# A change to a kernel

A Trainium2 kernel in raw Bass. Each change is traced through the code before it is run; then its result is given, and at the end why.

## The inputs

The reference program's inputs, by name, type and shape:

~~~text
L0_attn_x: float32 [8, 512, 128]
L0_attn_Wq: float32 [128, 1024]
L0_attn_Wk: float32 [128, 1024]
L0_attn_Wv: float32 [128, 1024]
L0_attn_Wo: float32 [1024, 128]
L0_attn_rel_emb: float32 [32, 16]
L0_ffn_gate_w: float32 [2, 128]
L0_ffn_w1: float32 [2, 128, 512]
L0_ffn_b1: float32 [2, 512]
L0_ffn_w2: float32 [2, 512, 128]
L0_ffn_b2: float32 [2, 128]
L0_ffn_sw1: float32 [128, 512]
L0_ffn_sb1: float32 [512]
L0_ffn_sw2: float32 [512, 128]
L0_ffn_sb2: float32 [128]
L0_c: float32 [8, 128]
L0_wmod: float32 [128, 768]
~~~

## The kernel

This version passes the check below. Parts that the changes do not touch are left out, as marked.

~~~python
from contextlib import ExitStack
import numpy as np
import concourse.bass as bass
from concourse import mybir
F32 = mybir.dt.float32
F16 = mybir.dt.float16
BF16 = mybir.dt.bfloat16
ALU = mybir.AluOpType
ACT = mybir.ActivationFunctionType
AXX = mybir.AxisListType.X
P = 128
B, S, D = 8, 512, 128
H, DK = 16, 64
TPB = S // P
TILES = B * TPB
PAIRS = H // 2
ITERS = B * PAIRS
RING = 3
UNROLL = 6
LOOPS = (ITERS - 4) // UNROLL
HID, EXPERTS = 512, 3
HC = HID // P
CHUNKS = EXPERTS * HC
EPS = 1e-5
# ... lines 25 to 29 left out
M_SCALE = 32.0
# ... lines 31 to 65 left out
def adaln_program(nc, ins, consts, out):
    x_d = ins["L0_attn_x"].rearrange("b s d -> (b s) d").rearrange("(t p) d -> p t d", p=P)
    out_d = out.rearrange("b s d -> (b s) d").rearrange("(t p) d -> p t d", p=P)
    bias_scratch = nc.dram_tensor("bias_scratch", (P, H, OFFS), F32, kind="Internal").ap()
    ctx = ExitStack()
    with ctx:
        ctx.enter_context(nc.allow_non_contiguous_dma(reason="small transposed vectors"))
        def sb(name, shape, dt=F32):
            return ctx.enter_context(nc.sbuf_tensor(name, shape, dt))
        def sem(name):
            return ctx.enter_context(nc.semaphore(name))
        bank = [ctx.enter_context(nc.psum_tensor(f"bank{i}", [P, 512], F32)) for i in range(8)]
        x = sb("x", [P, TILES * D])
        hT_hi = sb("hT_hi", [P, B * S], F16)
        hT_lo = sb("hT_lo", [P, B * S], F16)
# ... lines 81 to 83 left out
        attn_T = w_raw[:, 0:B * S]
        k_lo = sb("k_lo", [P, H * S], F16)
        exp_bias = sb("exp_bias", [P, H * BAND])
        pair_hi = sb("pair_hi", [P, 2 * S], F16)
        pair_lo = sb("pair_lo", [P, 2 * S], F16)
        q_hilo = sb("q_hilo", [P, RING * 2 * S], F16)
# ... lines 90 to 94 left out
        probs = sb("probs", [P, 2 * TPB * S])
# ... lines 96 to 100 left out
        ctxT = sb("ctxT", [P, S])
        ctxT_lo = sb("ctxT_lo", [P, S], F16)
        attn_part = sb("attn_part", [P, S])
        ident = sb("ident_sb", [P, P])
# ... lines 105 to 117 left out
        wmod = sb("wmod", [P, 6 * D])
        mod = sb("mod", [P, 6 * B])
        gates = sb("gates", [P, 2 * 4 * B])
        b1T = sb("b1T", [P, CHUNKS])
        b2T = sb("b2T", [P, EXPERTS + 2])
        b2g = sb("b2g", [P, B])
# ... lines 124 to 126 left out
        gate_lo = sb("gate_lo", [P, 2 * P], F16)
        stats = sb("stats", [P, TILES * 6])
        mean_var = sb("mean_var", [P, TILES * 2])
# ... lines 130 to 142 stand in the diff
         stored) = map(sem, ("consts_in", "x_in", "small_in", "attn_w_in", "ffn_w_in", "wmod_in", "bias_out",
                             "bias_in", "far_in", "spread_a", "spread_b", "stored"))
        mrow_in = [sem("mrow_in0"), sem("mrow_in1")]
        setup_dve = sem("setup_dve")
        setup_act = sem("setup_act")
        setup_pe = sem("setup_pe")
        w_hi_done, w_lo_done = sem("w_hi_done"), sem("w_lo_done")
        fills = sem("fills")
        far_rows = sem("far_rows")
        ln = [{k: sem(f"ln{ph}_{k}") for k in ("stats", "aggr", "eps", "rstd", "xn", "xT", "h32", "hi", "lo")}
              for ph in range(2)]
        (proj_done, scores_done, tops_done, top_done, topT_done, mrow_done, qkv_hi, qkv_lo, exp_done, band_done,
         lo_dve, lo_pool, pv_done, recip_done, norm_done, ctxT_done, ctx_out, ctx_lo, wo_done, wout_read,
# ... lines 156 to 162 stand in the diff
        block = ctx.enter_context(nc.Block())
        def st_bank(kt):
            return bank[kt % 2]
        def s_bank(t):
            return bank[2 + t % 2]
        PV, PROJ, TURN, WOUT = bank[4], bank[5], bank[6], bank[7]
        def slot(ring, hh):
            return (2 * ring + hh) * S
        def attention(eng, iteration):
            iteration(0, 0)
            iteration(1, 1)
            with eng.Fori(0, LOOPS) as j:
                for u in range(UNROLL):
# ... lines 176 to 181 stand in the diff
            (WQ, 1024, ins["L0_attn_Wq"]), (WK, 1024, ins["L0_attn_Wk"]), (WV, 1024, ins["L0_attn_Wv"]),
            (WO, 1024, ins["L0_attn_Wo"].rearrange("(g p) n -> p g n", p=P)),
            (W1, 1024, ins["L0_ffn_w1"].rearrange("e d h -> d e h")),
# ... lines 185 to 197 left out
        def w_view(o, n, src):
            t = w_raw[:, o:o + n]
            return t if len(src.shape) == 2 else t.rearrange("p (g n) -> p g n", n=src.shape[-1])
        @block.sync
        def _(sp):
            sp.dma_start(x[:, :].rearrange("p (t d) -> p t d", d=D), x_d).then_inc(x_in, 16)
            for o, n, src in w_pieces[:ATTN_PIECES]:
                sp.dma_start(w_view(o, n, src), src).then_inc(attn_w_in, 16)
            for o, n, src in w_pieces[ATTN_PIECES:]:
                sp.dma_start(w_view(o, n, src), src).then_inc(ffn_w_in, 16)
            sp.wait_ge(setup_act, 3)
            sp.dma_start(bias_scratch.rearrange("p h m -> h p m"),
                         eb_row[:, :].unsqueeze(1).to_broadcast([H, P, OFFS])).then_inc(bias_out, 16)
            sp.wait_ge(bias_out, 16)
            toeplitz = bass.AP(tensor=bias_scratch.tensor, offset=bias_scratch.offset + P - 1,
                               ap=[[H * OFFS - 1, P], [OFFS, H], [1, BAND]])
            sp.dma_start(exp_bias[:, :].rearrange("p (h c) -> p h c", h=H), toeplitz).then_inc(bias_in, 16)
            def max_row_in(n, ring, hh):
                sp.wait_ge(mrow_done, 2 * n + hh + 1)
# ... lines 217 to 219 left out
            def spread(dst, src, done):
                sp.dma_start(dst.rearrange("p (h c) -> p h c", h=2), src).then_inc(done, 16)
            def spread_q(n, ring):
                o = slot(ring, 0)
                sp.wait_ge(qkv_hi, 3 * n + 1)
                spread(q_hilo[0:DK, o:o + 2 * S], pair_hi[:, 0:S], spread_a)
                spread(q_ext[0:DK, o:o + 2 * S], pair_hi[:, 0:S], spread_b)
                sp.wait_ge(qkv_lo, 3 * n + 1)
                spread(q_hilo[DK:P, o:o + 2 * S], pair_lo[:, 0:S], spread_a)
            def spread_k(n, ring):
                o = slot(ring, 0)
                sp.wait_ge(qkv_hi, 3 * n + 2)
                spread(k_hihi[0:DK, o:o + 2 * S], pair_hi[:, S:2 * S], spread_a)
                spread(k_hihi[DK:P, o:o + 2 * S], pair_hi[:, S:2 * S], spread_a)
                sp.wait_ge(qkv_lo, 3 * n + 2)
                at = (((n + PAIRS) << 1) & (2 * PAIRS - 2)) << 9
                spread(k_lo[0:DK, bass.ds(at, 2 * S)], pair_lo[:, S:2 * S], spread_b)
            def iteration(it, i):
                max_row_in(it, i % RING, 1)
                if not is_at(it, ITERS - 2) and not is_at(it, ITERS - 1):
                    spread_q(it + 2, (i + 2) % RING)
                    spread_k(it + 2, (i + 2) % RING)
                if not is_at(it, ITERS - 1):
                    max_row_in(it + 1, (i + 1) % RING, 0)
            sp.wait_ge(far_in, 16 * 2 * RING)
            spread_q(0, 0)
            spread_k(0, 0)
            max_row_in(0, 0, 0)
# ... lines 248 to 260 stand in the diff
            pool.dma_start(cT[:, 0:B], ins["L0_c"].rearrange("b d -> d b")).then_inc(small_in, 16)
            pool.dma_start(rel[:, :], ins["L0_attn_rel_emb"]).then_inc(small_in, 16)
            pool.dma_start(relT[:, :], ins["L0_attn_rel_emb"].rearrange("n h -> h n")).then_inc(small_in, 16)
            pool.dma_start(rel_all[:, :].rearrange("p (n h) -> p n h", h=H),
                           bass.AP(tensor=ins["L0_attn_rel_emb"].tensor, offset=ins["L0_attn_rel_emb"].offset,
                                   ap=[[0, P], [H, BUCKETS], [1, H]])).then_inc(small_in, 16)
            pool.dma_start(wmod[:, :], ins["L0_wmod"]).then_inc(wmod_in, 16)
            pool.dma_start(b1T[:, 0:2 * HC].rearrange("p (e c) -> p e c", e=2),
                           ins["L0_ffn_b1"].rearrange("e (c p) -> p e c", p=P)).then_inc(small_in, 16)
            pool.dma_start(b1T[:, 2 * HC:3 * HC],
                           ins["L0_ffn_sb1"].rearrange("(c p) -> p c", p=P)).then_inc(small_in, 16)
            pool.dma_start(b2T[:, 0:2], ins["L0_ffn_b2"].rearrange("e p -> p e")).then_inc(small_in, 16)
            pool.dma_start(b2T[:, 2:3], ins["L0_ffn_sb2"].rearrange("(p o) -> p o", o=1)).then_inc(small_in, 16)
            pool.dma_start(gateT[:, :], ins["L0_ffn_gate_w"].rearrange("e p -> p e")).then_inc(small_in, 16)
# ... lines 275 to 292 stand in the diff
            def numerators(n, hh):
                g2 = ((n & (PAIRS - 1)) * 2 + hh) * BAND
                for kt in range(TPB):
                    q0, q1, c0 = band_of(kt)
                    o = (hh * TPB + kt) * S
                    pool.wait_ge(exp_done, 8 * n + 4 * hh + kt + 1)
                    at = ((g2 << kt) >> kt) + c0
                    pool.tensor_tensor(probs[:, o + q0:o + q1], probs[:, o + q0:o + q1],
                                       exp_bias[:, bass.ds(at, q1 - q0)], ALU.mult).then_inc(band_done, 1)
                    if kt in POOL_LO:
                        pool.wait_ge(band_done, 8 * n + 4 * hh + kt + 1)
                        pool.tensor_tensor(probs_lo[:, o:o + S], probs[:, o:o + S],
                                           probs[:, o:o + S].bitcast(BF16)[:, 1:2 * S:2],
                                           ALU.subtract).then_inc(lo_pool, 1)
            def context_lo(n):
                pool.wait_ge(ctx_out, n + 1)
                pool.tensor_tensor(ctxT_lo[:, :], ctxT[:, :], ctxT[:, :].bitcast(BF16)[:, 1:2 * S:2],
                                   ALU.subtract).then_inc(ctx_lo, 1)
            def add_pairs(m):
                y = attn_T[:, bass.ds(((m >> 2) & (B - 1)) * S, S)]
                pool.wait_ge(wout_read, m + 2)
                pool.wait_ge(summed, m + 1)
                pool.tensor_tensor(y, y, attn_part[:, :], ALU.add).then_inc(summed, 1)
            def iteration(it, i):
                if not is_at(it, 0) and not is_at(it, 1):
                    context_lo(it - 2)
                numerators(it, 0)
                numerators(it, 1)
                if i % 2 == 1 and not is_at(it, 1):
# ... lines 322 to 330 stand in the diff
            act.dma_start(onehot[:, :], consts["onehot"]).then_inc(consts_in, 16)
            act.dma_start(select[:, :], consts["select"]).then_inc(consts_in, 16)
            act.dma_start(rowmask[:, :], consts["rowmask"]).then_inc(consts_in, 16)
# ... lines 334 to 336 left out
            act.activation(cT[:, B:2 * B], cT[:, 0:B], ACT.Exp, scale=-1.0).then_inc(setup_act, 1)
            act.wait_ge(setup_pe, 1)
            act.activation(mod[:, :], PROJ[:, 0:6 * B], ACT.Copy).then_inc(setup_act, 1)
# ... lines 340 to 363 stand in the diff
            act.wait_ge(setup_dve, 12)
            act.activation(k_lo[DK:P, :].rearrange("p (a c) -> p a c", c=P),
                           far_tile[DK:P, :].unsqueeze(2).to_broadcast([DK, H * TPB, P]),
                           ACT.Copy).then_inc(far_rows, 1)
            def exponentials(n, hh, kts):
                for kt in kts:
                    if kt == 0 and not (isinstance(n, int) and n == 0):
                        act.wait_ge(pv_done, 2 * n - 1 + hh)
                    o = (hh * TPB + kt) * S
                    act.wait_ge(scores_done, 8 * n + 4 * hh + kt + 1)
                    act.activation(probs[:, o:o + S], st_bank(kt)[:, :], ACT.Exp).then_inc(exp_done, 1)
            def pair_hi_part(n, k):
# ... lines 376 to 379 left out
                act.activation(pair_hi[:, k * S:k * S + S], PROJ[:, :], ACT.Copy).then_inc(qkv_hi, 1)
            def v_hi_part(n, ring):
                act.wait_ge(proj_done, 3 * n + 3)
                o = ring * 2 * TPB * VP
                act.activation(v_hi[:, o:o + 2 * TPB * VP].rearrange("p (a c) -> p a c", c=VP)[:, :, 0:DK],
                               PROJ[:, :].rearrange("p (a c) -> p a c", c=DK), ACT.Copy).then_inc(qkv_hi, 1)
            def max_row_out(n, hh):
# ... lines 387 to 389 left out
                act.activation(max_row[:, hh * P:hh * P + P], TURN[0:TPB, 0:P], ACT.Copy,
                               scale=-1.0 / M_SCALE).then_inc(mrow_done, 1)
            def context_out(n):
                act.wait_ge(ctxT_done, n + 1)
                act.activation(ctxT[:, :], TURN[:, :], ACT.Copy).then_inc(ctx_out, 1)
            def attn_part_out(m):
                act.wait_ge(wo_done, 2 * m + 2)
                act.wait_ge(summed, m + 1)
                act.activation(attn_part[:, :], WOUT[:, :], ACT.Copy,
                               scale=gates[:, bass.ds((m >> 2) & (B - 1), 1)]).then_inc(wout_read, 1)
            def iteration(it, i):
                project, rate = not is_at(it, ITERS - 2) and not is_at(it, ITERS - 1), not is_at(it, ITERS - 1)
# ... lines 402 to 410 left out
                if i % 2 == 1 and not is_at(it, 1):
                    attn_part_out(it // 2 - 1 if isinstance(it, int) else (it >> 1) - 1)
# ... lines 413 to 416 left out
                if not is_at(it, 0):
# ... lines 418 to 420 left out
            v_hi_part(0, 0)
            max_row_out(0, 0)
            pair_hi_part(1, 0)
# ... lines 424 to 448 stand in the diff
            dve.reduce_max(rel_top[:, :], rel_all[:, :].rearrange("p (n h) -> p h n", h=H), AXX).then_inc(setup_dve, 1)
            dve.reduce_max(relT_ntop[:, :], relT[:, :], AXX).then_inc(setup_dve, 1)
            dve.wait_ge(setup_dve, 2)
            dve.tensor_scalar(relT_ntop[:, :], relT_ntop[:, :], -1.0, None, ALU.mult).then_inc(setup_dve, 1)
            dve.wait_ge(setup_act, 1)
            dve.tensor_scalar(cT[:, B:2 * B], cT[:, B:2 * B], 1.0, None, ALU.add).then_inc(setup_dve, 1)
            dve.wait_ge(setup_dve, 4)
            dve.reciprocal(cT[:, 2 * B:3 * B], cT[:, B:2 * B]).then_inc(setup_dve, 1)
            dve.wait_ge(setup_dve, 5)
            dve.tensor_tensor(cT[:, B:2 * B], cT[:, 0:B], cT[:, 2 * B:3 * B], ALU.mult).then_inc(setup_dve, 1)
            dve.wait_ge(setup_act, 2)
            dve.tensor_scalar(mod[:, B:2 * B], mod[:, B:2 * B], 1.0, None, ALU.add)
            dve.tensor_scalar(mod[:, 4 * B:5 * B], mod[:, 4 * B:5 * B], 1.0, None, ALU.add)
            for k, i in enumerate((2, 5)):
                raw = mod[:, i * B:i * B + B]
                o = k * 4 * B
                dve.tensor_scalar(gates[:, o + B:o + 2 * B], raw, -1.0, None, ALU.mult)
                dve.tensor_scalar(gates[:, o + 2 * B:o + 3 * B], raw, 0.0, 2.0, ALU.is_ge, ALU.mult)
                dve.drain()
                dve.tensor_tensor(gates[:, o + B:o + 2 * B], gates[:, o + B:o + 2 * B], raw, ALU.max)
                dve.tensor_scalar(gates[:, o + 2 * B:o + 3 * B], gates[:, o + 2 * B:o + 3 * B], -1.0, None, ALU.add)
                dve.drain()
                dve.tensor_scalar(gates[:, o + B:o + 2 * B], gates[:, o + B:o + 2 * B], 0.25, None, ALU.max)
                dve.drain()
# ... lines 473 to 491 stand in the diff
                dve.wait_ge(s["aggr"], TILES)
                dve.tensor_scalar(var_eps[:, :], mean_var[:, 1:2 * TILES:2], EPS, None, ALU.add).then_inc(s["eps"], 1)
                dve.wait_ge(s["rstd"], 1)
                with dve.Fori(0, B // 2) as j:
                    for par in range(2):
                        b = 2 * j + par
# ... lines 498 to 508 stand in the diff
                                  ALU.subtract).then_inc(w_lo_done, 1)
            dve.wait_ge(setup_pe, 3)
            dve.wait_ge(consts_in, 16 * 4)
            dve.tensor_tensor(far[:, 0:H], WOUT[:, 0:H], rel_top[:, :], ALU.subtract).then_inc(setup_dve, 1)
            dve.wait_ge(setup_dve, 8)
            dve.tensor_copy(far_hi[:, :], far[:, 0:H]).then_inc(setup_dve, 1)
            dve.wait_ge(setup_dve, 9)
            dve.tensor_tensor(far[:, H:2 * H], far[:, 0:H], far_hi[:, :], ALU.subtract).then_inc(wout_read, 1)
            dve.tensor_scalar(far[:, 2 * H:3 * H], far_hi[:, :], rowmask[:, 0:1], rowmask[:, 2:3],
                              ALU.mult, ALU.add).then_inc(setup_dve, 1)
            dve.wait_ge(setup_dve, 10)
            dve.scalar_tensor_tensor(far[:, 0:H], far[:, H:2 * H], rowmask[:, 1:2], far[:, 2 * H:3 * H],
                                     ALU.mult, ALU.add).then_inc(setup_dve, 1)
            dve.wait_ge(setup_dve, 11)
            dve.tensor_tensor(far_tile[:, :].rearrange("p (h j) -> p h j", j=TPB),
                              far[:, 0:H].unsqueeze(2).to_broadcast([P, H, TPB]),
                              rowmask[:, 3:3 + TPB].unsqueeze(1).to_broadcast([P, H, TPB]),
                              ALU.mult).then_inc(setup_dve, 1)
            dve.wait_ge(fills, 3)
            for e in range(2):
                sign = -1.0 if e == 0 else 1.0
                dve.tensor_scalar(ctx_n[:, e * P:e * P + P], ones[:, :], gateT[:, e:e + 1], sign, ALU.mult, ALU.mult)
# ... lines 531 to 538 left out
            dve.tensor_scalar(b2g[:, :], gates[:, 4 * B:5 * B], b2T[:, 4:5], None, ALU.mult).then_inc(setup_dve, 1)
            for k, (o, n, _) in enumerate(w_pieces[ATTN_PIECES:]):
                dve.wait_ge(w_hi_done, ATTN_PIECES + k + 1)
                dve.tensor_tensor(w_part(w_lo, o, n), w_source(o, n), w_part(w_hi, o, n),
                                  ALU.subtract).then_inc(w_lo_done, 1)
            def top(n, hh, t):
# ... lines 545 to 547 left out
                dve.reduce_max(row_max[:, hh * TPB + t:hh * TPB + t + 1], s_bank(t)[:, :], AXX).then_inc(top_done, 1)
            def lo(n, hh, kt):
# ... lines 550 to 553 left out
                dve.tensor_tensor(probs_lo[:, o:o + S], probs[:, o:o + S],
                                  probs[:, o:o + S].bitcast(BF16)[:, 1:2 * S:2], ALU.subtract).then_inc(lo_dve, 1)
            def pair_lo_part(n, k):
                dve.wait_ge(qkv_hi, 3 * n + k + 1)
                dve.tensor_tensor(pair_lo[:, k * S:k * S + S], PROJ[:, :], pair_hi[:, k * S:k * S + S],
                                  ALU.subtract).then_inc(qkv_lo, 1)
            def v_lo_part(n, ring):
                dve.wait_ge(qkv_hi, 3 * n + 3)
                o, ol = ring * 2 * TPB * VP, ring * 2 * TPB * DK
                dve.tensor_tensor(v_lo[:, ol:ol + 2 * TPB * DK].rearrange("p (a c) -> p a c", c=DK),
                                  PROJ[:, :].rearrange("p (a c) -> p a c", c=DK),
                                  v_hi[:, o:o + 2 * TPB * VP].rearrange("p (a c) -> p a c", c=VP)[:, :, 0:DK],
                                  ALU.subtract).then_inc(qkv_lo, 1)
            def normalise(n, hh):
                pvv = PV[:, 0:TPB * (DK + 1)].rearrange("p (t c) -> p t c", c=DK + 1)
                dve.wait_ge(pv_done, 2 * n + hh + 1)
# ... lines 570 to 573 left out
                dve.tensor_tensor(ctx_n[:, :].rearrange("p (t c) -> p t c", c=P)[:, :, hh * DK:hh * DK + DK],
                                  pvv[:, :, 0:DK], recip[:, :].unsqueeze(2).to_broadcast([P, TPB, DK]),
                                  ALU.mult).then_inc(norm_done, 1)
            def iteration(it, i):
# ... lines 578 to 584 left out
                if not is_at(it, 0):
# ... lines 586 to 588 left out
                for kt in DVE_LO:
                    lo(it, 0, kt)
# ... lines 591 to 598 left out
                if not is_at(it, 0):
                    normalise(it - 1, 1)
                for kt in DVE_LO:
                    lo(it, 1, kt)
# ... lines 603 to 605 left out
            for t in range(TPB):
                top(0, 0, t)
            pair_lo_part(1, 0)
# ... lines 609 to 637 stand in the diff
            pe.wait_ge(setup_dve, 6)
            for i in range(6):
                mm = pe.matmul(PROJ[:, i * B:i * B + B], wmod[:, i * D:i * D + D], cT[:, B:2 * B],
                               start=True, stop=True)
            mm.then_inc(setup_pe, 1)
# ... lines 643 to 650 stand in the diff
                        pe.wait_ge(s["h32"], 2 * j)
# ... lines 652 to 660 stand in the diff
                    pe.wait_ge(qkv_lo, 3 * n + count)
                h_hi, h_lo = hT_hi[:, bass.ds(b * S, S)], hT_lo[:, bass.ds(b * S, S)]
                pe.matmul(PROJ[:, :], w_hi[:, bass.ds(w + g * P, P)], h_hi, start=True, stop=False)
                pe.matmul(PROJ[:, :], w_lo[:, bass.ds(w + g * P, P)], h_hi, start=False, stop=False)
                pe.matmul(PROJ[:, :], w_hi[:, bass.ds(w + g * P, P)], h_lo, start=False,
                          stop=True).then_inc(proj_done, 1)
            def v_proj(n):
                b, g = (n >> 3) & (B - 1), n & (PAIRS - 1)
                pe.wait_ge(qkv_lo, 3 * n + 2)
                wv_hi, wv_lo = w_hi[:, bass.ds(WV + g * P, P)], w_lo[:, bass.ds(WV + g * P, P)]
                for t in range(TPB):
                    o = PROJ[:, t * P:t * P + P]
                    h_hi, h_lo = hT_hi[:, bass.ds(b * S + t * P, P)], hT_lo[:, bass.ds(b * S + t * P, P)]
                    pe.matmul(o, h_hi, wv_hi, start=True, stop=False)
                    pe.matmul(o, h_hi, wv_lo, start=False, stop=False)
                    mm = pe.matmul(o, h_lo, wv_hi, start=False, stop=True)
                mm.then_inc(proj_done, 1)
            def rough_scores(n, ring, hh, t):
                idx = 8 * n + 4 * hh + t
                o = slot(ring, hh)
                if not (isinstance(n, int) and n == 0) or hh or t >= 2:
                    pe.wait_ge(top_done, idx - 1)
                if hh == 0 and t == 0:
                    pe.wait_ge(spread_a, 64 * n + 64)
                pe.matmul(s_bank(t)[:, :], q_hilo[:, o + t * P:o + t * P + P], k_hihi[:, o:o + S],
                          start=True, stop=True).then_inc(tops_done, 1)
            def scores(n, ring, hh, kt):
                idx = 8 * n + 4 * hh + kt
                o = slot(ring, hh)
                if not (isinstance(n, int) and n == 0) or hh or kt >= 2:
                    pe.wait_ge(exp_done, idx - 1)
# ... lines 692 to 700 left out
            def turn_tops(n, hh):
                pe.wait_ge(top_done, 8 * n + 4 * hh + 4)
# ... lines 703 to 709 left out
                pe.transpose(TURN[0:TPB, 0:P], row_max[:, hh * TPB:hh * TPB + TPB], ident[:, :]).then_inc(topT_done, 1)
            def attend(n, ring, hh):
                pe.wait_ge(lo_dve, (2 * n + hh + 1) * len(DVE_LO))
                pe.wait_ge(lo_pool, (2 * n + hh + 1) * len(POOL_LO))
                pe.wait_ge(qkv_lo, 3 * n + 3)
                if not (is_at(n, 0) and hh == 0):
                    pe.wait_ge(norm_done, 2 * n + hh)
                for t in range(TPB):
                    o = t * (DK + 1)
                    for kt in range(TPB):
# ... lines 720 to 725 left out
                        mm = pe.matmul(PV[:, o:o + DK + 1], probs_lo[:, pcol:pcol + P], vh, start=False,
                                       stop=kt == TPB - 1)
                mm.then_inc(pv_done, 1)
            def turn_context(n):
                pe.wait_ge(norm_done, 2 * n + 2)
                if is_at(n, ITERS - 1):
                    pe.wait_ge(ctx_out, ITERS - 1)
                elif is_at(n, ITERS - 2):
                    pe.wait_ge(mrow_done, 2 * ITERS)
                else:
                    pe.wait_ge(mrow_done, 2 * n + 5)
                for t in range(TPB):
                    mm = pe.transpose(TURN[:, t * P:t * P + P], ctx_n[:, t * P:t * P + P], ident[:, :])
                mm.then_inc(ctxT_done, 1)
            def out_product(n, odd):
                g = n & (PAIRS - 1)
                c_hi = ctxT[:, :].bitcast(BF16)[:, 1:2 * S:2]
                pe.wait_ge(ctx_lo, n + 1)
                if not odd:
                    pe.wait_ge(wout_read, (n >> 1) + 1)
                pe.matmul(WOUT[:, :], w_hi[:, bass.ds(WO + g * P, P)], c_hi, start=not odd, stop=False)
                pe.matmul(WOUT[:, :], w_lo[:, bass.ds(WO + g * P, P)], c_hi, start=False, stop=False)
                pe.matmul(WOUT[:, :], w_hi[:, bass.ds(WO + g * P, P)], ctxT_lo[:, :], start=False,
                          stop=odd).then_inc(wo_done, 1)
            def iteration(it, i):
# ... lines 751 to 785 left out
                if after:
                    turn_context(it - 1)
            pe.wait_ge(ln[0]["lo"], B)
            pe.wait_ge(w_lo_done, ATTN_PIECES)
            pe.wait_ge(setup_dve, 8)
# ... lines 791 to 800 left out
            rough_scores(0, 0, 1, 0)
            rough_scores(0, 0, 1, 1)
            pe.wait_ge(far_in, 16 * 2 * RING)
# ... lines 804 to 821 stand in the diff
                if e == 2:
                    x_hi, x_lo = hT_hi[:, bass.ds(b * S, S)], hT_lo[:, bass.ds(b * S, S)]
                else:
                    x_hi, x_lo = xm[:, 2 * e * S:2 * e * S + S], xm[:, (2 * e + 1) * S:(2 * e + 2) * S]
                    if c % HC == 0:
                        pe.wait_ge(masked, 4 * b + 2 * e + 2)
# ... lines 828 to 833 stand in the diff
                pe.matmul(hb[:, :], w_lo[:, w:w + P], x_hi, start=False, stop=False)
                pe.matmul(hb[:, :], w_hi[:, w:w + P], x_lo, start=False, stop=True).then_inc(up_done, 1)
            def down(b, c):
                e = (2, 0, 1)[c // HC]
                w = W2 + (e * HC + c % HC) * D
# ... lines 839 to 855 stand in the diff
                    pe.matmul(bank[3][:, :], g_hi, h_hi, start=e == 0, stop=False)
# ... lines 857 to 872 stand in the diff
def kernel(**inputs):
    import concourse.bacc as bacc
    from concourse.bass_utils import run_bass_kernel_spmd
# ... lines 876 to 884 left out
    out = nc.dram_tensor("out_y", (B, S, D), F32, kind="ExternalOutput").ap()
# ... lines 886 to 888 left out
~~~

## The check

Each version is built for the chip and then run in the instruction-level simulator with its race detector on. The run must end, and the outputs must be finite and agree with the reference within bounds. A version can fail by a data race, a semaphore race, a deadlock, NaN or inf, wrong values, a read of memory that it has not written, or a refusal by the build. The simulator fills memory that was never written with NaN and refuses most reads of bytes that still belong to an earlier tile.

## Change 1, to the kernel above

~~~diff
--- before.py
+++ after.py
@@ -130,13 +130,13 @@
         var_eps = sb("var_eps", [P, TILES])
         minus_half = sb("minus_half", [P, TILES])
         rstd = sb("rstd", [P, TILES])
-        xn = probs[:, 0:2 * S]
-        h32 = probs[:, 2 * S:4 * S]
-        hid = probs[:, 4 * S:8 * S]
+        xn = [probs[:, 0:2 * S], pair_hi[:, :].bitcast(F32)]
+        h32 = [probs[:, 2 * S:4 * S], pair_lo[:, :].bitcast(F32)]
+        hid = probs[:, 0:4 * S]
         hid_lo = probs_lo[:, 0:4 * S]
         xm = probs_lo[:, 4 * S:8 * S]
         moe_T = ctx_n
-        x_out = q_hilo[:, :].bitcast(F32)
+        back_T = ctxT
         def mod_col(i, b):
             return mod[:, bass.ds(i * B + b, 1)]
         (consts_in, x_in, small_in, attn_w_in, ffn_w_in, wmod_in, bias_out, bias_in, far_in, spread_a, spread_b,
@@ -156,7 +156,7 @@
          summed) = map(sem, ("proj_done", "scores_done", "tops_done", "top_done", "topT_done", "mrow_done", "qkv_hi",
                              "qkv_lo", "exp_done", "band_done", "lo_dve", "lo_pool", "pv_done", "recip_done",
                              "norm_done", "ctxT_done", "ctx_out", "ctx_lo", "wo_done", "wout_read", "summed"))
-        attn_back, resid = sem("attn_back"), sem("resid")
+        back_in, attn_back, resid = sem("back_in"), sem("attn_back"), sem("resid")
         (gate_done, masked, up_done, hid_done, hid_lo_done, down_done, moe_done, moe_back, y_done) = map(
             sem, ("gate_done", "masked", "up_done", "hid_done", "hid_lo_done", "down_done", "moe_done", "moe_back",
                   "y_done"))
@@ -176,6 +176,12 @@
                     iteration(UNROLL * j + 2 + u, 2 + u)
             iteration(ITERS - 2, ITERS - 2)
             iteration(ITERS - 1, ITERS - 1)
+        def batches(eng, experts):
+            experts(0, 0)
+            with eng.Fori(0, B // 2 - 1) as j:
+                for u in range(2):
+                    experts(2 * j + 1 + u, (1 + u) % 2)
+            experts(B - 1, 1)
         def is_at(it, n):
             return isinstance(it, int) and it == n
         w_pieces = [
@@ -248,13 +254,10 @@
             spread_q(1, 1)
             spread_k(1, 1)
             attention(sp, iteration)
-            with sp.Fori(0, B // 2) as j:
-                for par in range(2):
-                    b = 2 * j + par
-                    sp.wait_ge(y_done, b + 1)
-                    sp.dma_start(out_d[:, bass.ds(b * TPB, TPB), :],
-                                 x_out[:, par * S:par * S + S].rearrange("p (t d) -> p t d", d=D)
-                                 ).then_inc(stored, 16)
+            with sp.Fori(0, B) as b:
+                sp.wait_ge(y_done, b + 1)
+                sp.dma_start(out_d[:, bass.ds(b * TPB, TPB), :],
+                             x[:, bass.ds(b * S, S)].rearrange("p (t d) -> p t d", d=D)).then_inc(stored, 16)
             sp.wait_ge(stored, 16 * B)
         @block.gpsimd
         def _(pool):
@@ -275,18 +278,27 @@
             pool.memset(minus_half[:, :], -0.5).then_inc(fills, 1)
             pool.memset(v_hi[:, :], 1.0).then_inc(fills, 1)
             pool.memset(ones[:, :], 1.0).then_inc(fills, 1)
-            def layernorm(ph):
-                s = ln[ph]
+            def layernorm():
+                s = ln[0]
                 pool.wait_ge(s["eps"], 1)
                 pool.tensor_tensor(rstd[:, :], var_eps[:, :], minus_half[:, :], ALU.pow).then_inc(s["rstd"], 1)
                 with pool.Fori(0, B // 2) as j:
                     for par in range(2):
                         b = 2 * j + par
                         pool.wait_ge(s["hi"], b + 1)
-                        pool.tensor_tensor(hT_lo[:, bass.ds(b * S, S)], h32[:, par * S:par * S + S],
+                        pool.tensor_tensor(hT_lo[:, bass.ds(b * S, S)], h32[0][:, par * S:par * S + S],
                                            hT_hi[:, bass.ds(b * S, S)], ALU.subtract).then_inc(s["lo"], 1)
+            def second_layernorm(b, par):
+                s = ln[1]
+                o = par * TPB
+                pool.wait_ge(s["eps"], b + 1)
+                pool.tensor_tensor(rstd[:, o:o + TPB], var_eps[:, o:o + TPB], minus_half[:, 0:TPB],
+                                   ALU.pow).then_inc(s["rstd"], 1)
+                pool.wait_ge(s["hi"], b + 1)
+                at = bass.ds(b * S, S)
+                pool.tensor_tensor(hT_lo[:, at], h32[1][:, :], hT_hi[:, at], ALU.subtract).then_inc(s["lo"], 1)
             pool.wait_ge(fills, 1)
-            layernorm(0)
+            layernorm()
             pool.wait_ge(w_lo_done, len(w_pieces))
             pool.memset(attn_T, 0.0).then_inc(summed, 1)
             pool.wait_ge(bias_in, 16)
@@ -322,9 +334,13 @@
                     add_pairs(it // 2 - 1 if isinstance(it, int) else (it >> 1) - 1)
             attention(pool, iteration)
             context_lo(ITERS - 2)
+            second_layernorm(0, 0)
             context_lo(ITERS - 1)
             add_pairs(ITERS // 2 - 1)
-            layernorm(1)
+            def experts(b, par):
+                if not is_at(b, B - 1):
+                    second_layernorm(b + 1, 1 - par)
+            batches(pool, experts)
         @block.scalar
         def _(act):
             act.dma_start(ident[:, :], consts["ident"]).then_inc(consts_in, 16)
@@ -340,24 +356,39 @@
             act.wait_ge(setup_pe, 2)
             act.wait_ge(setup_dve, 4)
             act.activation(eb_row[:, :], TURN[0:H, 0:OFFS], ACT.Exp, bias=relT_ntop[:, 0:1]).then_inc(setup_act, 1)
-            def layernorm(ph):
-                s = ln[ph]
-                shift, scale = (0, 1) if ph == 0 else (3, 4)
+            def layernorm():
+                s = ln[0]
                 with act.Fori(0, B // 2) as j:
                     for par in range(2):
                         b = 2 * j + par
                         act.wait_ge(s["xT"], b + 1)
                         act.wait_ge(s["lo"], 2 * j)
-                        act.activation(h32[:, par * S:par * S + S], bank[par][:, :], ACT.Identity,
-                                       bias=mod_col(shift, b), scale=mod_col(scale, b)).then_inc(s["h32"], 1)
+                        act.activation(h32[0][:, par * S:par * S + S], bank[par][:, :], ACT.Identity,
+                                       bias=mod_col(0, b), scale=mod_col(1, b)).then_inc(s["h32"], 1)
                         act.wait_ge(s["h32"], b + 1)
-                        act.activation(hT_hi[:, bass.ds(b * S, S)], h32[:, par * S:par * S + S],
+                        act.activation(hT_hi[:, bass.ds(b * S, S)], h32[0][:, par * S:par * S + S],
                                        ACT.Copy).then_inc(s["hi"], 1)
+            def second_layernorm(b):
+                s = ln[1]
+                act.wait_ge(s["xT"], b + 1)
+                if not is_at(b, 0):
+                    act.wait_ge(s["lo"], b)
+                act.activation(h32[1][:, :], PROJ[:, :], ACT.Identity,
+                               bias=mod_col(3, b), scale=mod_col(4, b)).then_inc(s["h32"], 1)
+                act.wait_ge(s["h32"], b + 1)
+                act.activation(hT_hi[:, bass.ds(b * S, S)], h32[1][:, :], ACT.Copy).then_inc(s["hi"], 1)
+            def back_copy(b):
+                act.wait_ge(summed, 2 + (b + 1) * TPB)
+                if is_at(b, 1):
+                    act.wait_ge(wo_done, ITERS)
+                else:
+                    act.wait_ge(attn_back, b)
+                act.activation(back_T[:, :], attn_T[:, bass.ds(b * S, S)], ACT.Copy).then_inc(back_in, 1)
             act.wait_ge(attn_w_in, 16 * ATTN_PIECES)
             for o, n, _ in w_pieces[:ATTN_PIECES]:
                 act.activation(w_part(w_hi, o, n), w_source(o, n), ACT.Copy).then_inc(w_hi_done, 1)
             act.wait_ge(setup_dve, 7)
-            layernorm(0)
+            layernorm()
             act.wait_ge(ffn_w_in, 16 * (len(w_pieces) - ATTN_PIECES))
             for o, n, _ in w_pieces[ATTN_PIECES:]:
                 act.activation(w_part(w_hi, o, n), w_source(o, n), ACT.Copy).then_inc(w_hi_done, 1)
@@ -424,25 +455,32 @@
             pair_hi_part(1, 1)
             v_hi_part(1, 1)
             attention(act, iteration)
+            second_layernorm(0)
             context_out(ITERS - 1)
-            attn_part_out(ITERS // 2 - 1)
-            layernorm(1)
-            with act.Fori(0, B // 2) as j:
-                for par in range(2):
-                    b = 2 * j + par
-                    for c in range(CHUNKS):
-                        e = (2, 0, 1)[c // HC]
-                        act.wait_ge(up_done, CHUNKS * b + c + 1)
-                        if c >= 4:
-                            act.wait_ge(down_done, CHUNKS * b + c - 3)
-                        else:
-                            act.wait_ge(down_done, CHUNKS * b)
-                        act.activation(hid[:, (c % 4) * S:(c % 4) * S + S], bank[c % 2][:, :], ACT.Relu,
-                                       bias=b1T[:, e * HC + c % HC:e * HC + c % HC + 1]).then_inc(hid_done, 1)
-                    act.wait_ge(down_done, CHUNKS * b + CHUNKS)
+            def experts(b, par):
+                for c in range(CHUNKS):
+                    if c == 2 and is_at(b, 0):
+                        attn_part_out(ITERS // 2 - 1)
+                    if c == 3 and not is_at(b, B - 1):
+                        back_copy(b + 1)
+                    if c == 10 and not is_at(b, B - 1):
+                        second_layernorm(b + 1)
+                    e = (2, 0, 1)[c // HC]
+                    act.wait_ge(up_done, CHUNKS * b + c + 1)
+                    if c >= 4:
+                        act.wait_ge(down_done, CHUNKS * b + c - 3)
+                    elif is_at(b, 0):
+                        act.wait_ge(pv_done, 2 * ITERS - 1)
+                    else:
+                        act.wait_ge(down_done, CHUNKS * b)
+                    act.activation(hid[:, (c % 4) * S:(c % 4) * S + S], bank[c % 2][:, :], ACT.Relu,
+                                   bias=b1T[:, e * HC + c % HC:e * HC + c % HC + 1]).then_inc(hid_done, 1)
+                act.wait_ge(down_done, CHUNKS * b + CHUNKS)
+                if not is_at(b, 0):
                     act.wait_ge(moe_back, b)
-                    act.activation(moe_T[:, :], bank[2][:, :], ACT.Identity, bias=b2g[:, bass.ds(b, 1)],
-                                   scale=gates[:, bass.ds(4 * B + b, 1)]).then_inc(moe_done, 1)
+                act.activation(moe_T[:, :], bank[2][:, :], ACT.Identity, bias=b2g[:, bass.ds(b, 1)],
+                               scale=gates[:, bass.ds(4 * B + b, 1)]).then_inc(moe_done, 1)
+            batches(act, experts)
         @block.vector
         def _(dve):
             dve.wait_ge(small_in, 16 * 9)
@@ -473,19 +511,12 @@
                 last = dve.tensor_tensor(gates[:, o:o + B], gates[:, o + B:o + 2 * B],
                                          gates[:, o + 2 * B:o + 3 * B], ALU.mult)
             last.then_inc(setup_dve, 1)
-            def layernorm(ph):
-                s = ln[ph]
-                with dve.Fori(0, B // 2) as j:
-                    for par in range(2):
-                        b = 2 * j + par
-                        xb = x[:, bass.ds(b * S, S)]
-                        if ph == 1:
-                            dve.wait_ge(attn_back, b + 1)
-                            dve.tensor_tensor(xb, xb, bank[2 + par][:, :], ALU.add).then_inc(resid, 1)
-                            dve.wait_ge(resid, b + 1)
-                        for t in range(TPB):
-                            dve.bn_stats(stats[:, bass.ds((b * TPB + t) * 6, 6)],
-                                         x[:, bass.ds(b * S + t * P, P)]).then_inc(s["stats"], 1)
+            def layernorm():
+                s = ln[0]
+                with dve.Fori(0, TILES // 8) as j:
+                    for k in range(8):
+                        dve.bn_stats(stats[:, bass.ds((8 * j + k) * 6, 6)],
+                                     x[:, bass.ds((8 * j + k) * P, P)]).then_inc(s["stats"], 1)
                 dve.wait_ge(s["stats"], TILES)
                 for n in range(TILES):
                     dve.bn_aggr(mean_var[:, 2 * n:2 * n + 2], stats[:, 6 * n:6 * n + 6]).then_inc(s["aggr"], 1)
@@ -498,11 +529,37 @@
                         dve.wait_ge(s["xT"], 2 * j)
                         for t in range(TPB):
                             n = b * TPB + t
-                            dve.tensor_scalar(xn[:, par * S + t * P:par * S + t * P + P],
+                            dve.tensor_scalar(xn[0][:, par * S + t * P:par * S + t * P + P],
                                               x[:, bass.ds(b * S + t * P, P)], mean_var[:, bass.ds(2 * n, 1)],
                                               rstd[:, bass.ds(n, 1)], ALU.subtract, ALU.mult).then_inc(s["xn"], 1)
+            def add_attention(b):
+                dve.wait_ge(attn_back, b + 1)
+                xb = x[:, bass.ds(b * S, S)]
+                dve.tensor_tensor(xb, xb, PROJ[:, :], ALU.add).then_inc(resid, 1)
+            def row_stats(b, par):
+                dve.wait_ge(resid, b + 1)
+                for t in range(TPB):
+                    o = (par * TPB + t) * 6
+                    dve.bn_stats(stats[:, o:o + 6], x[:, bass.ds(b * S + t * P, P)]).then_inc(ln[1]["stats"], 1)
+            def variances(b, par):
+                s = ln[1]
+                dve.wait_ge(s["stats"], (b + 1) * TPB)
+                for t in range(TPB):
+                    n = par * TPB + t
+                    dve.bn_aggr(mean_var[:, 2 * n:2 * n + 2], stats[:, 6 * n:6 * n + 6]).then_inc(s["aggr"], 1)
+                dve.wait_ge(s["aggr"], (b + 1) * TPB)
+                o = par * TPB
+                dve.tensor_scalar(var_eps[:, o:o + TPB], mean_var[:, 2 * o + 1:2 * (o + TPB):2], EPS, None,
+                                  ALU.add).then_inc(s["eps"], 1)
+            def normalise_rows(b, par):
+                dve.wait_ge(ln[1]["rstd"], b + 1)
+                for t in range(TPB):
+                    n = par * TPB + t
+                    dve.tensor_scalar(xn[1][:, t * P:t * P + P], x[:, bass.ds(b * S + t * P, P)],
+                                      mean_var[:, 2 * n:2 * n + 1], rstd[:, n:n + 1], ALU.subtract,
+                                      ALU.mult).then_inc(ln[1]["xn"], 1)
             dve.wait_ge(x_in, 16)
-            layernorm(0)
+            layernorm()
             for k, (o, n, _) in enumerate(w_pieces[:ATTN_PIECES]):
                 dve.wait_ge(w_hi_done, k + 1)
                 dve.tensor_tensor(w_part(w_lo, o, n), w_source(o, n), w_part(w_hi, o, n),
@@ -609,29 +666,43 @@
             pair_lo_part(1, 1)
             attention(dve, iteration)
             normalise(ITERS - 1, 0)
+            add_attention(0)
+            row_stats(0, 0)
+            variances(0, 0)
             normalise(ITERS - 1, 1)
-            layernorm(1)
-            with dve.Fori(0, B // 2) as j:
-                for par in range(2):
-                    b = 2 * j + par
-                    dve.wait_ge(gate_done, b + 1)
-                    for e in range(2):
-                        for k, src in enumerate((hT_hi, hT_lo)):
-                            o = (2 * e + k) * S
-                            dve.scalar_tensor_tensor(xm[:, o:o + S], bank[3][:, :], 0.0,
-                                                     src[:, bass.ds(b * S, S)],
-                                                     ALU.is_gt if e == 1 else ALU.is_le,
-                                                     ALU.mult).then_inc(masked, 1)
-                    for c in range(CHUNKS):
-                        o = (c % 4) * S
-                        dve.wait_ge(hid_done, CHUNKS * b + c + 1)
-                        dve.tensor_tensor(hid_lo[:, o:o + S], hid[:, o:o + S],
-                                          hid[:, o:o + S].bitcast(BF16)[:, 1:2 * S:2],
-                                          ALU.subtract).then_inc(hid_lo_done, 1)
-                    dve.wait_ge(moe_back, b + 1)
-                    dve.wait_ge(stored, 32 * j)
-                    dve.tensor_tensor(x_out[:, par * S:par * S + S], x[:, bass.ds(b * S, S)], bank[4][:, :],
-                                      ALU.add).then_inc(y_done, 1)
+            normalise_rows(0, 0)
+            def mask(b, e):
+                dve.wait_ge(gate_done, b + 1)
+                for k, src in enumerate((hT_hi, hT_lo)):
+                    o = (2 * e + k) * S
+                    dve.scalar_tensor_tensor(xm[:, o:o + S], bank[3][:, :], 0.0, src[:, bass.ds(b * S, S)],
+                                             ALU.is_gt if e == 1 else ALU.is_le, ALU.mult).then_inc(masked, 1)
+            def block_output(b):
+                dve.wait_ge(moe_back, b + 1)
+                xb = x[:, bass.ds(b * S, S)]
+                dve.tensor_tensor(xb, xb, bank[4][:, :], ALU.add).then_inc(y_done, 1)
+            def experts(b, par):
+                more = not is_at(b, B - 1)
+                for c in range(CHUNKS):
+                    o = (c % 4) * S
+                    dve.wait_ge(hid_done, CHUNKS * b + c + 1)
+                    dve.tensor_tensor(hid_lo[:, o:o + S], hid[:, o:o + S],
+                                      hid[:, o:o + S].bitcast(BF16)[:, 1:2 * S:2],
+                                      ALU.subtract).then_inc(hid_lo_done, 1)
+                    if c < 2:
+                        mask(b, c)
+                    if c == 3 and not is_at(b, 0):
+                        block_output(b - 1)
+                    if c == 5 and more:
+                        add_attention(b + 1)
+                    if c == 6 and more:
+                        row_stats(b + 1, 1 - par)
+                    if c == 7 and more:
+                        variances(b + 1, 1 - par)
+                    if c == 8 and more:
+                        normalise_rows(b + 1, 1 - par)
+            batches(dve, experts)
+            block_output(B - 1)
         @block.tensor
         def _(pe):
             pe.wait_ge(wmod_in, 16)
@@ -643,8 +714,8 @@
             pe.wait_ge(consts_in, 16 * 4)
             pe.matmul(TURN[0:H, 0:OFFS], rel[:, :], onehot[:, :], start=True, stop=True).then_inc(setup_pe, 1)
             pe.matmul(WOUT[:, 0:H], select[:, :], rel[:, :], start=True, stop=True).then_inc(setup_pe, 1)
-            def layernorm(ph):
-                s = ln[ph]
+            def layernorm():
+                s = ln[0]
                 with pe.Fori(0, B // 2) as j:
                     for par in range(2):
                         b = 2 * j + par
@@ -652,9 +723,19 @@
                         pe.wait_ge(s["xn"], TPB * b + TPB)
                         for t in range(TPB):
                             o = par * S + t * P
-                            mm = pe.transpose(bank[par][:, t * P:t * P + P], xn[:, o:o + P], ident[:, :])
+                            mm = pe.transpose(bank[par][:, t * P:t * P + P], xn[0][:, o:o + P], ident[:, :])
                         mm.then_inc(s["xT"], 1)
-            layernorm(0)
+            def turn_back(b, src):
+                for t in range(TPB):
+                    mm = pe.transpose(PROJ[:, t * P:t * P + P], src[:, t * P:t * P + P], ident[:, :])
+                mm.then_inc(attn_back, 1)
+            def turn_rows(b):
+                pe.wait_ge(resid, b + 1)
+                pe.wait_ge(ln[1]["xn"], TPB * b + TPB)
+                for t in range(TPB):
+                    mm = pe.transpose(PROJ[:, t * P:t * P + P], xn[1][:, t * P:t * P + P], ident[:, :])
+                mm.then_inc(ln[1]["xT"], 1)
+            layernorm()
             def q_or_k(n, w, count):
                 b, g = (n >> 3) & (B - 1), n & (PAIRS - 1)
                 if not (isinstance(n, int) and n == 0 and count == 0):
@@ -804,18 +885,11 @@
             pe.wait_ge(far_rows, 1)
             attention(pe, iteration)
             out_product(ITERS - 2, odd=False)
+            pe.wait_ge(qkv_lo, 3 * ITERS)
+            pe.wait_ge(summed, 1 + TPB)
+            turn_back(0, attn_T[:, 0:S])
             attend(ITERS - 1, (ITERS - 1) % RING, 1)
-            turn_context(ITERS - 1)
-            out_product(ITERS - 1, odd=True)
-            pe.wait_ge(summed, ITERS // 2 + 1)
-            for b in range(B):
-                if b >= 2:
-                    pe.wait_ge(resid, b - 1)
-                for t in range(TPB):
-                    o = b * S + t * P
-                    mm = pe.transpose(bank[2 + b % 2][:, t * P:t * P + P], attn_T[:, o:o + P], ident[:, :])
-                mm.then_inc(attn_back, 1)
-            layernorm(1)
+            turn_rows(0)
             def up(b, c):
                 e = (2, 0, 1)[c // HC]
                 w = W1 + e * HID + (c % HC) * P
@@ -828,6 +902,8 @@
                 hb = bank[c % 2]
                 if c >= 2:
                     pe.wait_ge(hid_done, CHUNKS * b + c - 1)
+                elif is_at(b, 0):
+                    pe.wait_ge(exp_done, 8 * ITERS)
                 else:
                     pe.wait_ge(hid_done, CHUNKS * b)
                 pe.matmul(hb[:, :], w_hi[:, w:w + P], x_hi, start=True, stop=False)
@@ -839,17 +915,16 @@
                 o = (c % 4) * S
                 h_hi = hid[:, o:o + S].bitcast(BF16)[:, 1:2 * S:2]
                 pe.wait_ge(hid_lo_done, CHUNKS * b + c + 1)
-                if c == 0:
+                if c == 0 and not is_at(b, 0):
                     pe.wait_ge(moe_done, b)
                 pe.matmul(bank[2][:, :], w_hi[:, w:w + P], h_hi, start=c == 0, stop=False)
                 pe.matmul(bank[2][:, :], w_lo[:, w:w + P], h_hi, start=False, stop=False)
                 pe.matmul(bank[2][:, :], w_hi[:, w:w + P], hid_lo[:, o:o + S], start=False,
                           stop=c == CHUNKS - 1).then_inc(down_done, 1)
-            pe.wait_ge(ln[1]["lo"], B)
-            pe.wait_ge(w_lo_done, len(w_pieces))
-            pe.wait_ge(setup_dve, 13)
-            with pe.Fori(0, B) as b:
-                pe.wait_ge(masked, 4 * b)
+            def gate(b):
+                pe.wait_ge(ln[1]["lo"], b + 1)
+                if not is_at(b, 0):
+                    pe.wait_ge(masked, 4 * b)
                 for e in range(2):
                     g_hi, g_lo = gate_hi[:, e * P:e * P + P], gate_lo[:, e * P:e * P + P]
                     h_hi, h_lo = hT_hi[:, bass.ds(b * S, S)], hT_lo[:, bass.ds(b * S, S)]
@@ -857,16 +932,40 @@
                     pe.matmul(bank[3][:, :], g_lo, h_hi, start=False, stop=False)
                     mm = pe.matmul(bank[3][:, :], g_hi, h_lo, start=False, stop=e == 1)
                 mm.then_inc(gate_done, 1)
+            def turn_moe(b):
+                pe.wait_ge(moe_done, b + 1)
+                if is_at(b, 0):
+                    pe.wait_ge(norm_done, 2 * ITERS)
+                else:
+                    pe.wait_ge(y_done, b)
+                for t in range(TPB):
+                    mm = pe.transpose(bank[4][:, t * P:t * P + P], moe_T[:, t * P:t * P + P], ident[:, :])
+                mm.then_inc(moe_back, 1)
+            def experts(b, par):
+                more = not is_at(b, B - 1)
+                gate(b)
+                if is_at(b, 0):
+                    turn_context(ITERS - 1)
                 for c in range(CHUNKS + 2):
                     if c < CHUNKS:
                         up(b, c)
+                    if c == 1 and is_at(b, 0):
+                        out_product(ITERS - 1, odd=True)
                     if c >= 2:
                         down(b, c - 2)
-                pe.wait_ge(moe_done, b + 1)
-                pe.wait_ge(y_done, b)
-                for t in range(TPB):
-                    mm = pe.transpose(bank[4][:, t * P:t * P + P], moe_T[:, t * P:t * P + P], ident[:, :])
-                mm.then_inc(moe_back, 1)
+                    if c == 2 and not is_at(b, 0):
+                        turn_moe(b - 1)
+                    if c == 4 and more:
+                        pe.wait_ge(back_in, b + 1)
+                        pe.wait_ge(ln[1]["h32"], b + 1)
+                        turn_back(b + 1, back_T)
+                    if c == 11 and more:
+                        turn_rows(b + 1)
+            pe.wait_ge(w_lo_done, len(w_pieces))
+            pe.wait_ge(setup_dve, 13)
+            pe.wait_ge(top_done, 8 * ITERS)
+            batches(pe, experts)
+            turn_moe(B - 1)
 _INS = ['L0_attn_x', 'L0_attn_Wq', 'L0_attn_Wk', 'L0_attn_Wv', 'L0_attn_Wo', 'L0_attn_rel_emb', 'L0_ffn_gate_w',
         'L0_ffn_w1', 'L0_ffn_b1', 'L0_ffn_w2', 'L0_ffn_b2', 'L0_ffn_sw1', 'L0_ffn_sb1', 'L0_ffn_sw2', 'L0_ffn_sb2',
         'L0_c', 'L0_wmod']
~~~

### Trace

1. Hunks in order.
   - Aliases: `xn`, `h32` become lists (phase 1 in `pair_hi`, `pair_lo` as F32), `hid` moves to `probs[:, 0:4 * S]`, `x_out` goes, `back_T = ctxT`.
   - New semaphore `back_in`.
   - `batches`: batch 0, a loop for 1 to 6, batch 7.
   - SP: stores straight from `x`.
   - Pool: `second_layernorm(b, par)`, interleaved with the attention tail.
   - ACT: `second_layernorm`, `back_copy`, reordered `experts`.
   - DVE: per-batch residual, stats, variances, normalise, masks and output.
   - PE: `turn_back`, `turn_rows`, `gate`, `turn_moe`, with PROJ, bank[2], bank[3] and bank[4] and new waits. The whole-run `summed` wait of `ITERS // 2 + 1` is removed.

2. Constants: TILES = 32, ITERS = 64, CHUNKS = 12, S = 512. `batches` runs `experts(0, 0)`, then j = 0, 1, 2 with u = 0, 1, giving b = 1..6 and par 1, 0, 1, 0, 1, 0, then `experts(7, 1)`. Every batch runs once, with par equal to b mod 2.

3. Aliases. `pair_hi` is [P, 1024] F16, which is [P, 512] as F32, so one batch fits. Can `normalise_rows(0, 0)` overwrite `pair_hi` while SP's spreads still read it? DVE waited `attn_back` 1. PE raises that in `turn_back(0, ...)` after its attention loop, and `rough_scores` on PE waits `spread_a` up to 64 * 63 + 64. The `spread_b` wait presumably belongs to `scores`, whose remaining lines are left out. Nothing printed contradicts the order.

4. `hid` on probs 0:4S. The first ACT write for b = 0 waits `pv_done` 127, raised by `attend(63, 0)`, the last reader of the hh = 0 half; `attend(63, 1)` reads 4S:8S. `xm` takes probs_lo 4S:8S, and `mask` waits `gate_done` 1, from a matmul behind `attend(63, 1)` on PE. The Trainium skill's TensorE page states that matmuls start and complete in program order, so that reader has finished. The region is protected.

5. PROJ over one batch. `turn_back` writes it. `add_attention` waits `attn_back` b+1 and raises `resid`; `turn_rows` waits `resid` b+1 and writes PROJ; ACT waits `xT` b+1 and raises `h32`; the next `turn_back(b + 1)` waits `h32` b+1. For batch 0, `turn_back` is preceded by `qkv_lo` 192, the end of the projection reads. The bank has one user at a time.

6. `xn[1]` reuse: does DVE rewrite it before PE's transpose read it? `normalise_rows(b+1)` follows `add_attention(b+1)`, which waits `attn_back` b+2. PE raises that only after `h32` b+1, which follows `turn_rows(b)`. For `h32[1]`, ACT waits `lo` b, so Pool has read the previous batch. Closed for both.

7. Start of the tail, cycle test. PE: turn_back(0), attend(63, 1), turn_rows(0), gate(0), turn_context(63). `gate(0)` needs `lo` 1: Pool's `second_layernorm(0, 0)` needs `eps` 1 from DVE and `hi` 1 from ACT, and ACT runs `second_layernorm(0)` before `context_out(63)`. DVE does `normalise(63, 1)` between `variances` and `normalise_rows`; it needs `pv_done` 128, from `attend(63, 1)`, ahead of `turn_rows`. There is no circular wait here. Then `out_product(63)` at c = 1 needs `ctx_lo` 64, which Pool supplies after `context_out`, and ACT's `attn_part_out(31)` at c = 2 needs `wo_done` 64. These resolve.

8. Now the count of `summed`. Increments printed: `pool.memset(attn_T, 0.0).then_inc(summed, 1)` gives 1. Each `add_pairs(m)` ends `.then_inc(summed, 1)`. In Pool's iteration it is called for odd `it` other than 1: it = 3..63 gives m = 0..30, 31 calls; the explicit `add_pairs(ITERS // 2 - 1)` is m = 31. That is 32 calls and a final value of 33. The removed PE wait `pe.wait_ge(summed, ITERS // 2 + 1)` also used 33 for "all added". The Pool block is wholly printed between listing and diff, so no call is hidden there; no printed line elsewhere increments `summed`.

9. What value marks batch b complete? Its four additions are m = 4b..4b+3, so `summed` is 1 + (b + 1) * 4. PE's `pe.wait_ge(summed, 1 + TPB)` is 5 for batch 0, which agrees. ACT's copy reads:
   `act.wait_ge(summed, 2 + (b + 1) * TPB)`
   For argument 1 this is 10, where 9 would complete the batch; 10 is met, since m up to 8 was added during attention. For argument 4 it is 22, met likewise. For argument 6 it is 30, still met. For argument 7 it is 2 + 32 = 34.

10. Is argument 7 ever used? `if c == 3 and not is_at(b, B - 1): back_copy(b + 1)` runs for b = 6, the trip j = 2, u = 1, so the argument is 7. ACT waits for 34 while the semaphore stops at 33. Could something raise it later? Pool after the attention does only `second_layernorm(b + 1, ...)`, which raises `rstd` and `lo`. Nothing adds to `summed`.

11. Consequence at b = 6. ACT stops before its chunk 3. `hid_done` rests at 75 (12 * 6 + 3). PE can pass up(6, 4), which needs `hid_done` 75, then waits in its c = 4 trip at `down(6, 2)` or at `pe.wait_ge(back_in, b + 1)`, which needs 7 while `back_in` is 6. DVE waits `hid_done` 76. Pool waits `eps` 8. SP waits for later `y_done`. All wait on ACT.

12. Remaining places. `back_T` reuse: `back_copy(b)` waits `attn_back` b, that is, the transposes of batches 0..b-1; for 1 it waits `wo_done` 64, the last use of ctxT. bank[3] for the gate follows `top_done` 512 and later `masked` 4b. bank[4] waits `norm_done` 128, then `y_done` b. `moe_T` waits `moe_back` b. In-place `x` is stored only after `y_done` b+1. `stats` and `rstd` alternate by par. None of these fails earlier.

13. Weighing. The 34 against 33 holds on every schedule and is reached in batch 6; the buffer hand-offs checked before it are ordered by waits. The forecast is that ACT hangs in `back_copy(7)` and every other engine stops behind it.

Verdict before the run: it deadlocks (chance of passing: 3 in 100).

### Result

The version deadlocked.

~~~text
DeadlockException: Deadlock detected!
simulate(): machine quiescent with 7 timeline(s) still parked — deadlock:
  The program has branches, so an instruction said to be still to come may never run.
  Core 0: ACT is stuck at I-2303 (EventSemaphore, just before kernel.py:386): summed (Sem159) is 33 and must be >= 34. Everything found on this core that adds to it has run; PL I-1292 (TensorTensor, kernel.py:327) is the last in program order.
  Core 0: PE is stuck at I-7287 (EventSemaphore, just before kernel.py:730): back_in (Sem160) is 6 and must be >= 7. ACT I-2199 (Activation, kernel.py:386) adds 1 on each pass of its loop, and ACT is stuck in that loop at I-2303; 1 more instruction would add to it.
  Core 0: SP is stuck at I-7550 (FusedRegOps, just before kernel.py:259): y_done (Sem171) is 5 and must be >= 6. DVE I-3634 (TensorTensor, kernel.py:683) adds 1 on each pass of its loop, and DVE is stuck in that loop at I-3749; 3 more instructions would add to it.
  Core 0: PL is stuck at I-1323 (TensorTensor, kernel.py:295): ln1_eps (Sem132) is 7 and must be >= 8. DVE I-3698 (TensorScalarPtr, kernel.py:552) adds 1 on each pass of its loop, and DVE is stuck in that loop at I-3749; 1 more instruction would add to it.
  Core 0: DVE is stuck at I-3749 (TensorTensor, kernel.py:689): hid_done (Sem166) is 75 and must be >= 76. ACT I-2172 (Activation, kernel.py:476) adds 1 on each pass of its loop, and ACT is stuck in that loop at I-2303; 35 more instructions would add to it.
~~~

## Trying a fix

Steps 8 to 10 found this fault: line 386 is the wait of `back_copy(7)`, whose `2 + (b + 1) * TPB` asks `summed` for 34 after the memset and 32 `add_pairs` calls have left 33. The repair needs offset 1, as in PE's printed `1 + TPB`.

~~~diff
--- before.py
+++ after.py
@@ -379,5 +379,5 @@
                 act.activation(hT_hi[:, bass.ds(b * S, S)], h32[1][:, :], ACT.Copy).then_inc(s["hi"], 1)
             def back_copy(b):
-                act.wait_ge(summed, 2 + (b + 1) * TPB)
+                act.wait_ge(summed, 1 + (b + 1) * TPB)
                 if is_at(b, 1):
                     act.wait_ge(wo_done, ITERS)
~~~

The waits for batches 1 to 7 become 9, 13, up to 33: one memset plus the four additions of every batch up to that one, so each is reachable and still covers the data copied. All increments come from Pool in a chain of waits, so the lower counts bring no semaphore race. The risk left is a fault in batch 7 or the last stores, which the hang hid; the printed waits there match their totals. Chance of passing: 93 in 100.

The patched version passed the check.

The pass confirms that the hang came from the offset, and that batch 7 and the last stores hid no second fault in the simulator; the patched version was not run on a chip. The patch cures the fault and gives up no overlap. One detail of the cause is wrong: line 386 is not the wait, which stands "just before kernel.py:386"; that line is the activation that raises `back_in`.

## Why change 1 failed

The rule that decides the case is arithmetic in the code: a wait must not exceed the total of its semaphore's increments. Before the change `pe.wait_ge(summed, ITERS // 2 + 1)` asked for exactly that total, and PE transposed `attn_T` directly behind it. A chip would be harmed too (not run): the Trainium skill's page on debugging hangs lists unsatisfiable semaphore waits as a cause of hangs.

The trace in hindsight. The forecast of a deadlock was right, and steps 8 to 10 decided it. Step 10 has one false sentence that does not change its conclusion: after the attention Pool does not only run `second_layernorm`, but also `context_lo` and the explicit `add_pairs(ITERS // 2 - 1)`, the 32nd addition that step 8 counts. Step 11 left PE's stop open between `down(6, 2)` and the `back_in` wait. The message settles it for `back_in`; `down(6, 2)` needs `hid_lo_done` 75, which DVE had supplied. Step 3 rested partly on left-out lines of `scores` for the `spread_b` wait, and said so; the patched version keeps the same aliases and passed.

To carry over. When a change replaces one whole-run wait by per-batch thresholds on a counter, compute the threshold of the last batch and compare it with the total of all increments, the initial one included; earlier batches can pass with an excess of one.
